# A change to a kernel

A Trainium2 kernel in raw Bass. Each change is traced through the code before it is run; then its result is given, and at the end why.

## The inputs

From the reference program:

~~~python
kernel_name = 'mk_adj_ffn_d1_adj_r2_2a3826'
~~~

The reference program's inputs, by name, type and shape:

~~~text
x: float32 [64, 128, 128]
adj: int32 [64, 128, 128]
L0_gnn_W_msg: float32 [128, 128]
L0_gnn_W_upd: float32 [128, 128]
L0_gnn_bias: float32 [128]
L0_ffn_Wr: float32 [128, 8]
L0_ffn_br: float32 [8]
L0_ffn_ln_g: float32 [8, 128]
L0_ffn_ln_b: float32 [8, 128]
L0_ffn_W1: float32 [8, 128, 512]
L0_ffn_b1: float32 [8, 512]
L0_ffn_W2: float32 [8, 512, 128]
L0_ffn_b2: float32 [8, 128]
~~~

## The kernel

This version passes the check below. Parts that the changes do not touch are left out, as marked.

~~~python
import numpy as np
import concourse.bass as bass
from concourse import mybir
from contextlib import ExitStack
F32, F16, BF16, I32 = mybir.dt.float32, mybir.dt.float16, mybir.dt.bfloat16, mybir.dt.int32
ALU = mybir.AluOpType
ACT = mybir.ActivationFunctionType
AX = mybir.AxisListType
P = 128
B, N, D = 64, 128, 128
E, H = 8, 512
C = H // P
TOKENS = B * N
EPS = 1e-5
G = 8
HG = G // 2
STEPS = B // G
PAIRS = [(a, b) for a in range(E) for b in range(a + 1, E)]
NP = len(PAIRS)
SEG = TOKENS + P
PAD_SEG = NP * SEG
TILES = TOKENS // P + NP - 1
RING = 8
MU, RS, WA, WB, TOK, ROW = D, D + 1, D + 2, D + 3, D + 4, D + 8
BIG = -3.0e38
class Done:
    def __init__(self, engine, sem):
        self.engine, self.sem, self.base, self.n = engine, sem, 0, 0
    def __call__(self, instruction):
        instruction.then_inc(self.sem, 1)
        self.n += 1
        return self.base + self.n
    def wait(self, mark):
        self.engine.wait_ge(self.sem, mark)
    def rebase(self, base):
        self.base, self.n = base, 0
def moe_gnn(nc, x, adj, W_msg, W_upd, bias, Wr, br, ln_g, ln_b, W1, b1, W2, b2, out):
    ctx = ExitStack()
    with ctx:
        def sb(name, shape, dt):
            return ctx.enter_context(nc.sbuf_tensor(name, shape, dt))
        def sem(name):
            return ctx.enter_context(nc.semaphore(name))
        rows = nc.dram_tensor("rows", (PAD_SEG + P, ROW), F32, kind="Internal").ap()
# ... lines 45 to 56 left out
        padrow = sb("padrow", [P, ROW], F32)
        wr = sb("wr", [P, E], F32)
        brb = sb("brb", [P, E], F32)
        wgnn = sb("wgnn", [P, 2 * D], F32)
        bias_rows = sb("bias_rows", [3, 2, D], F32)
        bias_rest = sb("bias_rest", [3, 2, D], F32)
        bias_part = sb("bias_part", [3, 3, 2, D], BF16)
        bias3 = sb("bias3", [3, 2, D], BF16)
        sel3 = sb("sel3", [3, 3], F32)
        w1f = sb("w1f", [P, E, H], F32)
        w2f = sb("w2f", [P, E, C, D], F32)
        w1h = [sb(f"w1h{c}", [P, E, P], F16) for c in range(C)]
        w1l = [sb(f"w1l{c}", [P, E, P], F16) for c in range(C)]
        w2h = [sb(f"w2h{c}", [P, E, D], F16) for c in range(C)]
        w2l = [sb(f"w2l{c}", [P, E, D], F16) for c in range(C)]
        b1c = [sb(f"b1c{c}", [P, E], F32) for c in range(C)]
        small_rows = sb("small_rows", [2 * E + E * C, P], F32)
        small_cols = sb("small_cols", [P, 2 * E + E * C], F32)
        b2row = sb("b2row", [2, E, D], F32)
        b2s = sb("b2s", [E, D], F32)
        b2sc = sb("b2sc", [2, E, D], F32)
        b2hi = sb("b2hi", [2, E, D], F16)
        b2t = sb("b2t", [P, E, D], F16)
        b2hi32 = sb("b2hi32", [2, E, D], F32)
        halfsel = sb("halfsel", [2, 1], F32)
        ones2 = sb("ones2", [P, P], F16)
        b1s = sb("b1s", [P, C, E], F32)
        gsc = sb("gsc", [P, E], F32)
        amax = sb("amax", [P, 4], F32)
        amax_all = sb("amax_all", [P, 4], F32)
        amw = sb("amw", [P, E], F32)
        sc = sb("sc", [P, 16], F32)
        X = sb("X", [P, 3, G, D], F32)
        ADJ = sb("ADJ", [P, 2, G, N], I32)
        AF = sb("AF", [P, 2, G, N], F32)
        XN = sb("XN", [P, 2, G, D], F32)
        XNT = sb("XNT", [P, 2, HG * P], F32)
        UH = sb("UH", [P, G, 2 * D + 1], F32)
        T = sb("T", [P, 2, HG, D], F32)
        SR = sb("SR", [P, 4, G, ROW], F32)
        XT = sb("XT", [P, G, D], F32)
        XTT = sb("XTT", [P, 2, HG * P], F32)
        st1 = sb("st1", [P, G, 6], F32)
        mv1 = sb("mv1", [P, G, 2], F32)
        ve1 = sb("ve1", [P, G], F32)
        nm1 = sb("nm1", [P, 2, G], F32)
        r1 = sb("r1", [P, G], F32)
        st2 = sb("st2", [P, G, 6], F32)
        mv2 = sb("mv2", [P, G, 2], F32)
        nm2 = sb("nm2", [P, 2, G], F32)
        ve2 = sb("ve2", [P, 2, G], F32)
        r2 = sb("r2", [P, 2, G], F32)
        dg = sb("dg", [P, 4, G], F32)
        L = sb("L", [P, 4, G, E], F32)
        rt = sb("rt", [P, 20, G], F32)
        oh = sb("oh", [P, G, NP], BF16)
        carry = sb("carry", [P, NP], BF16)
        csum = sb("csum", [P, NP], BF16)
# ... lines 115 to 126 left out
        R = sb("R", [P, RING, ROW], F32)
# ... lines 128 to 135 left out
        bank = [ctx.enter_context(nc.psum_tensor(f"bank{i}", [P, 512], F32)) for i in range(8)]
        consts = sem("consts")
        gnn_w = sem("gnn_w")
        ffn_w = sem("ffn_w")
        w1_in, w2_in = sem("w1_in"), sem("w2_in")
        x_in = [sem(f"x_in{i}") for i in range(3)]
        adj_in = [sem(f"adj_in{i}") for i in range(2)]
        dve = sem("dve_done")
        setup_pe = sem("setup_pe")
        cols_ready, scales_ready = sem("cols_ready"), sem("scales_ready")
        w1_scaled, high_ready = sem("w1_scaled"), sem("high_ready")
        amax_in = sem("amax_in")
# ... lines 148 to 162 left out
        tab_ready, fill_ready, padded = sem("tab_ready"), sem("fill_ready"), sem("padded")
        weights_ready = sem("weights_ready")
        r_in = [sem(f"r_in{i}") for i in range(RING)]
        xs_ready, xtb_done, xh_ready, xl_ready = sem("xs_ready"), sem("xtb_done"), sem("xh_ready"), sem("xl_ready")
# ... lines 167 to 171 left out
        N_GNN_W = 8
        N_FFN_W = 3
        def wait_alone(eng, semaphore, value):
            eng.wait_ge(semaphore, value)
            eng.sem_inc(passed, 1)
        def live(j, lag, n):
            return not isinstance(j, int) or 0 <= j - lag < n
        def late(j, k):
            return not isinstance(j, int) or j - k >= 0
        def stage_a(step):
            for j in range(-2, STEPS + 2):
                step(j)
        def group(n):
            return 0 <= n < STEPS
        UH_BANK = (2, 0, 1, 2)
        def messages_of(g):
            return bank[3 + g // 3][:, g % 3 * (D + 1):(g % 3 + 1) * (D + 1)]
        B_FIRST = RING
        B_LAST = B_FIRST + (TILES - 3 - B_FIRST) // RING * RING
        def near(t, th, q, k):
            return t + k, th + (q + k) // RING, (q + k) % RING
        B_BLOCK = RING // 2
        B_SURE = TOKENS // P // RING * RING
        BLOCKS = list(range(B_SURE, B_LAST + 1, B_BLOCK))
        def needed(eng, t):
            used = nc.values_load(tiles_used[0:1, 0:1], engines=[eng.engine], min_val=0, max_val=TILES,
                                  skip_runtime_bounds_check_because="TILES is the most tiles that there can be")
            return eng.If(used > t - 3)
# ... lines 200 to 219 left out
        def pad_tails(eng, first, last):
            eng.wait_ge(fill_ready, 1)
            for p in range(first, last, 4):
                ends = nc.values_load_multi_w_load_instructions(
                    fill[0:1, p:p + 4], engines=[eng.engine], min_val=0, max_val=PAD_SEG - P,
                    skip_runtime_bounds_check_because="a segment holds all tokens and a tile more")[1]
                for at in ends:
                    eng.dma_start(rows[bass.ds(at, P), :], padrow[:, :]).then_inc(padded, 16)
        def load_experts(eng, t, n):
            return nc.values_load_multi_w_load_instructions(
                experts[0:1, bass.ds(t, 1), 0:n].rearrange("o t f -> o (t f)"), engines=[eng.engine], min_val=0,
                max_val=E - 1, skip_runtime_bounds_check_because="an expert's index times 0 or 1")[1]
        @block.sync
        def _(sp):
# ... lines 234 to 249 left out
            def load_rows(t, th, q):
                at = nc.values_load(tile_row[0:1, bass.ds(t, 1)], engines=[sp.engine], min_val=0, max_val=PAD_SEG,
                                    skip_runtime_bounds_check_because="a segment's row or that of the padding")
                if late(t, RING):
                    wait_alone(sp, stored[q], 16 * th)
                sp.dma_start(R[:, q], rows[bass.ds(at, P), :]).then_inc(r_in[q], 16)
            def step(t, th, q):
                if live(t, -3, TILES):
                    load_rows(*near(t, th, q, 3))
# ... lines 259 to 261 left out
            def all_stored(tiles):
                for q in range(min(RING, tiles)):
                    sp.wait_ge(stored[q], 16 * len(range(q, tiles, RING)))
# ... lines 265 to 269 left out
        def _(pool):
            n = [0]
            def const(instruction):
                instruction.then_inc(consts, 1)
                n[0] += 1
            def settle():
                pool.wait_ge(consts, n[0])
            const(pool.memset(ident[:], 0.0))
            const(pool.memset(nhalf[:], -0.5))
            const(pool.iota(tcol[:], pattern=[[0, 1]], base=0, channel_multiplier=1,
                            allow_small_or_imprecise_dtypes=True))
            const(pool.memset(ones_b[:], 1.0))
            const(pool.memset(UH[:, :, 2 * D:], 1.0))
# ... lines 283 to 286 left out
            def deviations(n):
                pool.wait_ge(ve1_ready, 2 * (n + 1))
                if n >= 1:
                    pool.wait_ge(xn_ready, G * n)
                pool.tensor_tensor(r1[:], ve1[:], nhalf[:, 0:G], ALU.pow).then_inc(r1_ready, 1)
                pool.wait_ge(r1_ready, 2 * n + 1)
                pool.tensor_tensor(nm1[:, 1], nm1[:, 0], r1[:], ALU.mult).then_inc(r1_ready, 1)
# ... lines 294 to 299 left out
            const(pool.memset(ones2[:], 0.0))
            const(pool.memset(amax[:], 0.0))
            settle()
            const(pool.affine_select(out=tri[:], in_=tri[:], compare_op=ALU.is_ge, fill=0.0, base=-1,
                                     pattern=[[1, P]], channel_multiplier=-1))
            const(pool.iota(rev[:], pattern=[[0, G], [-1, E]], base=E, channel_multiplier=0,
                            allow_small_or_imprecise_dtypes=True))
            off = 0
            for a in range(E - 1):
                k = E - 1 - a
                const(pool.iota(keys[:, :, off:off + k], pattern=[[0, G], [-1, k]],
                                base=E * (E - a) + E - (a + 1), channel_multiplier=0,
                                allow_small_or_imprecise_dtypes=True))
                const(pool.iota(exp_a[:, off:off + k], pattern=[[0, k]], base=a, channel_multiplier=0,
                                allow_small_or_imprecise_dtypes=True))
                const(pool.iota(exp_b[:, off:off + k], pattern=[[1, k]], base=a + 1, channel_multiplier=0,
                                allow_small_or_imprecise_dtypes=True))
                off += k
            const(pool.iota(rowb[:], pattern=[[0, G], [SEG, NP]], base=0, channel_multiplier=0,
                            allow_small_or_imprecise_dtypes=True))
            const(pool.iota(halfsel[:], pattern=[[0, 1]], base=0, channel_multiplier=1,
                            allow_small_or_imprecise_dtypes=True))
            const(pool.iota(tok[:], pattern=[[P, G]], base=0, channel_multiplier=1,
                            allow_small_or_imprecise_dtypes=True))
            const(pool.iota(padrow[:, TOK:TOK + 1].bitcast(I32), pattern=[[0, 1]], base=TOKENS,
                            channel_multiplier=0))
            assert n[0] == N_CONSTS, n[0]
            def scatter(n, graphs):
                if graphs[0] == 0:
                    pool.wait_ge(pos_ready, n + 1)
                for g in graphs:
                    pool.indirect_dma_start(rows[:, :], bass.IndirectOffsetOnAxis(ap=pos[:, n % 2, g:g + 1], axis=0),
                                            SR[:, n % 4, g, :], None).then_inc(scattered[n % 4], 16)
            def step(j):
# ... lines 334 to 348 left out
                if j == 0:
                    pool.wait_ge(amax_in, 1)
                    pool.partition_all_reduce(amax_all[:], amax[:], P, RMAX).then_inc(amax_out, 1)
            stage_a(step)
            def normal(t, th, q):
                wait_alone(pool, r_in[q], 16 * (th + 1))
                if late(t, 2):
                    wait_alone(pool, xtb_done, t - 1)
                pool.tensor_scalar(xs[:, q % 2], R[:, q, 0:D], R[:, q, MU:MU + 1], R[:, q, RS:RS + 1], ALU.subtract,
                                   ALU.mult).then_inc(xs_ready, 1)
            def store(t, th, q):
                wait_alone(pool, o_ready, t + 1)
                pool.indirect_dma_start(
                    out[:, :], bass.IndirectOffsetOnAxis(ap=R[:, q, TOK:TOK + 1].bitcast(I32), axis=0),
                    o[:, q, :], None, bounds_check=TOKENS - 1, oob_is_err=False).then_inc(stored[q], 16)
            def tile(t, th, q):
                if isinstance(t, int) and t == 0:
                    for s in range(3):
                        normal(s, 0, s)
                if live(t, -3, TILES):
                    normal(*near(t, th, q, 3))
                if live(t, 2, TILES):
                    store(*near(t, th, q, -2))
            stage_b(pool, tile, TILES + 2)
        @block.scalar
        def _(act):
            act.dma_start(wgnn[:, 0:D], W_upd).then_inc(gnn_w, 16)
            act.dma_start(wgnn[:, D:], W_msg).then_inc(gnn_w, 16)
            act.dma_start(b2s[:], b2).then_inc(gnn_w, 16)
            for g in range(2):
                act.dma_start(bias_rows[:, g, :], bias.rearrange("(o d) -> o d", o=1).partition_broadcast(3))\
                    .then_inc(gnn_w, 16)
            act.dma_start(wr[:], Wr).then_inc(gnn_w, 16)
            act.dma_start(brb[:], br.rearrange("(o e) -> o e", o=1).partition_broadcast(P)).then_inc(gnn_w, 16)
            act.dma_start(b2row[:], b2.rearrange("(o e) d -> o e d", o=1).partition_broadcast(2)).then_inc(gnn_w, 16)
            act.wait_ge(consts, N_EARLY)
            nc.scalar.activation(warm[:], nhalf[:, 0:1], ACT.Exp)
            act.dma_start(small_rows[0:E, :], ln_g).then_inc(ffn_w, 16)
            act.dma_start(small_rows[E:2 * E, :], ln_b).then_inc(ffn_w, 16)
            act.dma_start(small_rows[2 * E:, :], b1.rearrange("e (c p) -> (e c) p", p=P)).then_inc(ffn_w, 16)
            act.dma_start(w1f[:], W1.rearrange("e d h -> d e h")).then_inc(w1_in, 16)
            for e in range(2):
                act.dma_start(w2f[:, e * 4:(e + 1) * 4], W2[e * 4:(e + 1) * 4].rearrange("e (c p) d -> p e c d", p=P))\
                    .then_inc(w2_in, 16)
            def step(j):
                m = j + 1
                if group(m):
                    for h in range(2):
                        act.wait_ge(xnt_done, 2 * m + h + 1)
                        nc.scalar.activation(XNT[:, h], bank[h][:], ACT.Copy).then_inc(xnt_ready, 1)
                for k in range(2 * (j - 1), min(2 * j, E + 2 * C)) if j >= 1 else ():
                    c = k % C
                    if k == 0:
                        act.wait_ge(scales_ready, 1)
                    if k < E:
                        nc.scalar.activation(w1f[:, k], w1f[:, k], ACT.Copy, scale=gsc[:, k:k + 1])\
                            .then_inc(w1_scaled, 1)
                    elif k < E + C:
                        nc.scalar.activation(w2h[c][:], w2f[:, :, c], ACT.Copy, scale=sc[:, 4:5])\
                            .then_inc(high_ready, 1)
                    else:
                        act.wait_ge(w1_scaled, E)
                        nc.scalar.activation(w1h[c][:], w1f[:, :, c * P:(c + 1) * P], ACT.Copy).then_inc(high_ready, 1)
                if group(m):
                    for k in range(4):
                        act.wait_ge(uh_done, 4 * m + k + 1)
                        if m >= 1:
                            act.wait_ge(msg_used, G * m)
                        nc.scalar.activation(UH[:, 2 * k:2 * k + 2, 0:2 * D],
                                             bank[UH_BANK[k]][:].rearrange("p (g d) -> p g d", g=2), ACT.Copy)\
                            .then_inc(uh_ready, 1)
                if group(j + 2):
                    n = j + 2
                    act.wait_ge(adj_in[n % 2], 16 * (n // 2 + 1))
                    if n >= 2:
                        act.wait_ge(msg_done, 3 * (n - 1))
                    nc.scalar.activation(AF[:, n % 2], ADJ[:, n % 2], ACT.Copy).then_inc(adj_f32, 1)
                if group(j):
                    act.wait_ge(r2_ready, 3 * j + 2)
                    if j >= 1:
                        act.wait_ge(xt_done, 2 * j)
                    for g in range(G):
                        nc.scalar.activation(XT[:, g], SR[:, j % 4, g, 0:D], ACT.Identity, bias=nm2[:, 1, g:g + 1],
# ... lines 432 to 434 left out
                    nc.scalar.activation(rt[:, 7], rt[:, 6], ACT.Exp).then_inc(ex_ready, 1)
                if group(j):
                    for h in range(2):
                        act.wait_ge(xt_done, 2 * j + h + 1)
                        nc.scalar.activation(XTT[:, h], bank[h][:], ACT.Copy).then_inc(xtt_ready, 1)
                if group(j + 2):
                    act.wait_ge(r1_ready, 2 * (n + 1))
                    if n >= 2:
                        act.wait_ge(xnt_done, 2 * (n - 1))
                    for g in range(G):
                        nc.scalar.activation(XN[:, n % 2, g], X[:, n % 3, g], ACT.Identity, bias=nm1[:, 1, g:g + 1],
                                             scale=r1[:, g:g + 1]).then_inc(xn_ready, 1)
            stage_a(step)
            nc.scalar.activation(warm[:], nhalf[:, 0:1], ACT.Gelu)
            pad_tails(act, NP // 2 // 4 * 4, NP)
            def tile(t, th, q):
                def high(t, q):
                    act.wait_ge(xtb_done, t + 1)
                    nc.scalar.activation(xh[:, q], bank[6 + q % 2][:, 0:P], ACT.Copy).then_inc(xh_ready, 1)
                def gelu(t, q, k, ex):
                    u = 2 * t + k
                    z = 2 * (q % 2) + k
                    wait_alone(act, z_done, u + 1)
                    for c in range(C):
                        nc.scalar.activation(gl[:, z, c * P:(c + 1) * P], bank[z][:, c * P:(c + 1) * P], ACT.Gelu,
                                             bias=b1c[c][:, bass.ds(ex, 1)], scale=sc[:, 2:3])\
                            .then_inc(g_ready, 1)
                if isinstance(t, int) and t == 0:
                    act.wait_ge(weights_ready, 1 + 2 * C)
                    act.wait_ge(tab_ready, 8)
                    high(0, 0)
                if live(t, -1, TILES):
                    high(t + 1, (q + 1) % RING)
                if live(t, 0, TILES):
                    ex = load_experts(act, t, 2)
                    for c in range(C):
                        for k in range(2):
                            act.lower_ap(b1c[c][:, bass.ds(ex[k], 1)])
                    gelu(t, q, 0, ex[0])
                if live(t, 0, TILES):
                    gelu(t, q, 1, ex[1])
            stage_b(act, tile, TILES)
        @block.tensor
        def _(pe):
            mm = nc.tensor.matmul
            pe.wait_ge(consts, N_EARLY)
            def small_columns():
                ns = 2 * E + E * C
                pe.wait_ge(ffn_w, 16 * N_FFN_W)
                nc.tensor.transpose(bank[7][:, 0:ns], small_rows[:, :], ident[0:ns, 0:ns]).then_inc(setup_pe, 1)
            def beta_products():
                pe.wait_ge(cols_ready, 1)
                pe.wait_ge(w1_in, 16)
                for e in range(E):
                    for c in range(C):
                        mm(bank[7][:, c * E + e:c * E + e + 1], w1f[:, e, c * P:(c + 1) * P],
                           small_cols[:, E + e:E + e + 1], start=True, stop=True).then_inc(setup_pe, 1)
            def messages(m):
                if m >= 1:
                    pe.wait_ge(uh_ready, 4 * m)
                for h in range(2):
                    pe.wait_ge(xn_ready, G * m + HG * (h + 1))
                    for g in range(HG):
                        last = nc.tensor.transpose(bank[h][:, g * P:(g + 1) * P], XN[:, m % 2, h * HG + g, :], ident[:])
                    last.then_inc(xnt_done, 1)
                if m == 0:
                    pe.wait_ge(gnn_w, 16 * N_GNN_W)
                    pe.wait_ge(bias_ready, 1)
                for k in range(4):
                    pe.wait_ge(xnt_ready, 2 * m + k // 2 + 1)
                    if k == 3:
                        pe.wait_ge(uh_ready, 4 * m + 1)
                    to = bank[UH_BANK[k]]
                    for g in range(2):
                        at = (2 * k + g) % HG * P
                        mm(to[:, g * 2 * D:(g + 1) * 2 * D], XNT[:, k // 2, at:at + P], wgnn[:], start=(g == 0),
                           stop=False)
                    mm(to[:].rearrange("p (g d) -> p g d", g=2)[:, :, 0:D], ones_b[0:3, :], bias3[:], start=False,
                       stop=True).then_inc(uh_done, 1)
                pe.wait_ge(adj_f32, m + 1)
                if m >= 1:
                    pe.wait_ge(msg_used, G * m)
                for g in range(G):
                    pe.wait_ge(uh_ready, 4 * m + g // 2 + 1)
                    last = mm(messages_of(g), AF[:, m % 2, g, :], UH[:, g, D:], start=True, stop=True)
                    if g % 3 == 2 or g == G - 1:
                        last.then_inc(msg_done, 1)
            def logits(j):
# ... lines 523 to 531 left out
                for h in range(2):
# ... lines 533 to 535 left out
                    for g in range(HG):
                        gg = h * HG + g
                        last = mm(bank[6][:, gg * E:(gg + 1) * E], XTT[:, h, g * P:(g + 1) * P], wr[:],
                                  start=True, stop=True)
                    last.then_inc(lg_done, 1)
            def ranks(n):
                pe.wait_ge(oh_ready, n + 1)
                if n >= 1:
                    pe.wait_ge(pos_ready, n)
                mm(bank[7][:, 0:G * NP], tri[:], oh[:].rearrange("p g n -> p (g n)"), start=True, stop=False)
                for k in range(1, G):
                    mm(bank[7][:, k * NP:G * NP], ones_b[:], oh[:, 0:G - k].rearrange("p g n -> p (g n)"),
                       start=False, stop=False)
                mm(bank[7][:, 0:G * NP].rearrange("p (g n) -> p g n", g=G), ones_b[:],
                   carry[:].unsqueeze(1).to_broadcast([P, G, NP]), start=False, stop=True).then_inc(rank_done, 1)
            def totals():
                pe.wait_ge(oh_ready, STEPS)
                pe.wait_ge(lg_used, STEPS)
                for g in range(G):
                    mm(bank[6][:, 0:NP], ones_b[:], oh[:, g], start=(g == 0), stop=False)
                mm(bank[6][:, 0:NP], ones_b[:], carry[:], start=False, stop=True).then_inc(total_done, 1)
            def step(j):
                if j == STEPS + 1:
                    totals()
                if group(j - 2):
                    ranks(j - 2)
                if group(j - 1):
                    logits(j - 1)
                if group(j + 1):
                    messages(j + 1)
                if j == -1:
                    small_columns()
                if j == 0:
                    beta_products()
            stage_a(step)
            pe.wait_ge(fld_ready, 1)
            for f in range(3):
                mm(bank[5][0:1, f * P:(f + 1) * P], fld[:, f:f + 1], ident[:], start=True, stop=True)\
                    .then_inc(fld_row, 1)
            pe.wait_ge(weights_ready, 1 + 2 * C)
            pe.wait_ge(tab_ready, 8)
            def turn(t, q):
                pe.wait_ge(xs_ready, t + 1)
                nc.tensor.transpose(bank[6 + q % 2][:, 0:P], xs[:, q % 2, :], ident[:]).then_inc(xtb_done, 1)
            def up(t, q, k, ex):
                z = 2 * (q % 2) + k
                if k == 0:
                    pe.wait_ge(xl_ready, t + 1)
                for c in range(C):
                    zz = bank[z][:, c * P:(c + 1) * P]
                    wh = w1h[c][:, bass.ds(ex, 1), :]
                    mm(zz, wh, xh[:, q], start=True, stop=False)
                    mm(zz, wh, xl[:, q], start=False, stop=False)
                    last = mm(zz, w1l[c][:, bass.ds(ex, 1), :], xh[:, q], start=False, stop=True)
                last.then_inc(z_done, 1)
            def down(t, q, k, ex):
                u, z = 2 * t + k, 2 * (q % 2) + k
                pe.wait_ge(h_ready, 2 * (u + 1))
                y = bank[4 + q % 2][:, k * D:(k + 1) * D]
                mm(y, ones2[:], b2t[:, bass.ds(ex, 1), :], start=True, stop=False)
                for c in range(C):
                    mm(y, hh[:, z, c * P:(c + 1) * P], w2h[c][:, bass.ds(ex, 1), :], start=False, stop=False)
                    mm(y, hh[:, z, c * P:(c + 1) * P], w2l[c][:, bass.ds(ex, 1), :], start=False, stop=False)
                    last = mm(y, hl[:, z, c * P:(c + 1) * P], w2h[c][:, bass.ds(ex, 1), :], start=False,
                              stop=(c == C - 1))
                last.then_inc(y_done, 1)
            def addresses_up(ex):
                for c in range(C):
                    for w in (w1h, w1l):
                        pe.lower_ap(w[c][:, bass.ds(ex, 1), :], for_matmul_weights=True)
            def addresses_down(ex):
                pe.lower_ap(b2t[:, bass.ds(ex, 1), :])
                for c in range(C):
                    for w in (w2h, w2l):
                        pe.lower_ap(w[c][:, bass.ds(ex, 1), :])
# ... lines 611 to 631 left out
        def _(v):
            ts, tt, stt = nc.vector.tensor_scalar, nc.vector.tensor_tensor, nc.vector.scalar_tensor_tensor
            done = Done(v, dve)
            def bias_parts():
                v.wait_ge(consts, N_EARLY)
                for k in range(3):
                    done(ts(sel3[:, k:k + 1], tcol[0:3, :], float(k), None, ALU.is_equal))
                v.wait_ge(gnn_w, 16 * N_GNN_W)
                rest = bias_rows
                for k in range(3):
                    m = done(nc.vector.tensor_copy(bias_part[:, k], rest[:]))
                    done.wait(m)
                    if k < 2:
                        m = done(tt(bias_rest[:], rest[:], bias_part[:, k], ALU.subtract))
                        rest = bias_rest
                        done.wait(m)
                m = done(ts(bias3[:], bias_part[:, 0], sel3[:, 0:1], None, ALU.mult))
                done.wait(m)
                m = done(stt(bias3[:], bias_part[:, 1], sel3[:, 1:2], bias3[:], ALU.mult, ALU.add))
                done.wait(m)
                stt(bias3[:], bias_part[:, 2], sel3[:, 2:3], bias3[:], ALU.mult, ALU.add).then_inc(bias_ready, 1)
            def columns():
                v.wait_ge(setup_pe, 1)
                nc.vector.tensor_copy(small_cols[:], bank[7][:, 0:2 * E + E * C]).then_inc(cols_ready, 1)
            def scales():
                v.wait_ge(w2_in, 32)
                v.wait_ge(gnn_w, 16 * N_GNN_W)
                done(nc.vector.tensor_reduce(amax[:, 1:2], w2f[:].rearrange("p e c d -> p (e c d)"), AX.X, ALU.max,
                                             apply_absolute_value=True))
                done(nc.vector.tensor_reduce(amax[0:E, 3:4], b2s[:], AX.X, ALU.max, apply_absolute_value=True))
                v.wait_ge(cols_ready, 1)
                done(tt(amw[:], amw[:], small_cols[:, 0:E], ALU.mult))
                v.wait_ge(setup_pe, 1 + E * C)
                mb = done(tt(b1s[:], bank[7][:, 0:E * C].rearrange("p (c e) -> p c e", c=C),
                             small_cols[:, 2 * E:].rearrange("p (e c) -> p c e", c=C), ALU.add))
                done.wait(mb)
                for c in range(C):
                    done(nc.vector.tensor_copy(b1c[c][:], b1s[:, c]))
                done(nc.vector.tensor_reduce(amax[:, 2:3], b1s[:].rearrange("p c e -> p (c e)"), AX.X, ALU.max,
                                             apply_absolute_value=True))
                nc.vector.tensor_reduce(amax[:, 0:1], amw[:], AX.X, ALU.max, apply_absolute_value=True)\
                    .then_inc(amax_in, 1)
                v.wait_ge(amax_out, 1)
                m = done(ts(sc[:, 0:1], amax_all[:, 0:1], 1e-30, None, ALU.max))
                m = done(tt(sc[:, 1:2], amax_all[:, 1:2], amax_all[:, 3:4], ALU.max))
                done.wait(m)
                done(ts(sc[:, 1:2], sc[:, 1:2], 1e-30, None, ALU.max))
                m = done(stt(sc[:, 7:8], sc[:, 0:1], float(D), amax_all[:, 2:3], ALU.mult, ALU.add))
                done.wait(m)
                m = done(ts(sc[:, 8:9], sc[:, 7:8], 1.0, None, ALU.max))
                done.wait(m)
                done(ts(sc[:, 9:10].bitcast(I32), sc[:, 0:1].bitcast(I32), 0x7F800000, None, ALU.bitwise_and))
                done(ts(sc[:, 10:11].bitcast(I32), sc[:, 1:2].bitcast(I32), 0x7F800000, None, ALU.bitwise_and))
                m = done(ts(sc[:, 11:12].bitcast(I32), sc[:, 8:9].bitcast(I32), 0x7F800000, None, ALU.bitwise_and))
                done.wait(m)
                m = done(nc.vector.reciprocal(sc[:, 12:15], sc[:, 9:12]))
                done.wait(m)
                done(ts(sc[:, 2:3], sc[:, 9:10], 2.0 ** -9, None, ALU.mult))
                done(ts(sc[:, 3:4], sc[:, 12:13], 2.0 ** 9, None, ALU.mult))
                done(ts(sc[:, 4:5], sc[:, 13:14], 2.0 ** 9, None, ALU.mult))
                done(ts(sc[:, 5:6], sc[:, 14:15], 2.0 ** 14, None, ALU.mult))
                m = done(tt(sc[:, 6:7], sc[:, 10:11], sc[:, 11:12], ALU.mult))
                done.wait(m)
                done(ts(sc[:, 6:7], sc[:, 6:7], 2.0 ** -23, None, ALU.mult))
                ts(gsc[:], small_cols[:, 0:E], sc[:, 3:4], None, ALU.mult).then_inc(scales_ready, 1)
            def b2_rows():
                done(ts(b2sc[:], b2row[:], sc[0:2, 4:5], None, ALU.mult))
                m = done(ts(ones2[0:2, :], ident[0:2, :], 0.0, sc[0:2, 5:6], ALU.mult, ALU.add))
                done.wait(m)
                m = done(nc.vector.tensor_copy(b2hi[:], b2sc[:]))
                done.wait(m)
                m = done(tt(b2hi32[:], b2sc[:], b2hi[:], ALU.subtract))
                done.wait(m)
                m = done(tt(b2hi32[:], b2hi32[:], b2hi[:], ALU.subtract))
                done.wait(m)
                stt(b2t[0:2].rearrange("p e d -> p (e d)"), b2hi32[:].rearrange("p e d -> p (e d)"), halfsel[:, 0:1],
                    b2hi[:].rearrange("p e d -> p (e d)"), ALU.mult, ALU.add)\
                    .then_inc(weights_ready, 1)
            def low_halves(c):
                v.wait_ge(high_ready, C + c + 1)
                tt(w1l[c][:], w1f[:, :, c * P:(c + 1) * P], w1h[c][:], ALU.subtract).then_inc(weights_ready, 1)
                stt(w2l[c][:], w2f[:, :, c], sc[:, 4:5], w2h[c][:], ALU.mult, ALU.subtract)\
                    .then_inc(weights_ready, 1)
            l, q1, o1_, q2 = (L[:, i] for i in range(4))
            m1, k1, m2, k2, hi, key, gap, ex, den, w1_, w2_, sw, dw, sdw, lo = (rt[:, i] for i in range(15))
            shape = [P, G, E]
            def wide(a):
                return a.unsqueeze(2).to_broadcast(shape)
            class Statistics:
                def __init__(self, rows_of, st, mv):
                    self.rows_of, self.st, self.mv, self.marks = rows_of, st, mv, []
                def one(self):
                    k = len(self.marks)
                    if k < G:
                        self.marks.append(done(nc.vector.bn_stats(self.st[:, k], self.rows_of(k))))
                    elif k < 2 * G:
                        done.wait(self.marks[k - G])
                        self.marks.append(done(nc.vector.bn_aggr(self.mv[:, k - G], self.st[:, k - G])))
                def rest(self):
                    while len(self.marks) < 2 * G:
                        self.one()
                    return self.marks[-1]
            def residual(j):
# ... lines 735 to 740 left out
                done.wait(m)
                m = done(ts(dg[:, 0], dg[:, 3], 1.0, None, ALU.max))
                done.wait(m)
                m = done(nc.vector.reciprocal(dg[:, 1], dg[:, 0]))
                done.wait(m)
                stt(dg[:, 2], dg[:, 3], 0.0, dg[:, 1], ALU.is_gt, ALU.mult).then_inc(deg_ready, 1)
                v.wait_ge(deg_ready, j + 1)
                for g in range(G):
                    stt(T[:, g // HG, g % HG], messages_of(g)[:, 0:D], dg[:, 2, g:g + 1], UH[:, g, 0:D],
                        ALU.mult, ALU.add).then_inc(msg_used, 1)
                if j >= 4:
                    v.wait_ge(scattered[j % 4], 16 * G * (j // 4))
                for h in range(2):
                    v.wait_ge(msg_used, HG * (2 * j + h + 1))
                    stt(SR[:, j % 4, h * HG:(h + 1) * HG, 0:D], T[:, h], 0.0, X[:, j % 3, h * HG:(h + 1) * HG],
                        ALU.max, ALU.add).then_inc(x2_ready, 1)
                v.wait_ge(x2_ready, 2 * (j + 1))
            def places(n, stats):
# ... lines 759 to 761 left out
                v.wait_ge(rank_done, n + 1)
                with nc.allow_low_precision(reason="whole numbers of at most 256"):
                    mc = done(nc.vector.tensor_reduce(csum[:], oh[:].rearrange("p g n -> p n g"), AX.X, ALU.add))
                mr = done(tt(rk[:], bank[7][:, 0:G * NP].rearrange("p (g n) -> p g n", g=G), rowb[:], ALU.add))
                done.wait(m)
# ... lines 767 to 772 left out
                done.wait(m)
                m = done(ts(w1_, w1_, sc[:, 6:7], None, ALU.mult))
                stats.one()
                done.wait(m)
# ... lines 777 to 783 left out
                m = done(tt(sdw, sw, dw, ALU.mult))
                mt = done(ts(tok[:], tok[:], float(G * N), None, ALU.add))
                stats.one()
                done.wait(m)
# ... lines 788 to 792 left out
                with nc.allow_low_precision(reason="sums of whole numbers below 2**24"):
                    nc.vector.tensor_reduce(pos[:, n % 2], rk[:], AX.X, ALU.add).then_inc(pos_ready, 1)
            def route(n, stats):
                v.wait_ge(lg_done, 2 * (n + 1))
# ... lines 797 to 799 left out
                v.wait_ge(lg_used, n + 1)
                m = done(nc.vector.tensor_reduce(m1, l, AX.X, ALU.max))
                stats.one()
                done.wait(m)
# ... lines 804 to 808 left out
                done.wait(m)
                m = done(nc.vector.tensor_reduce(k1, q1, AX.X, ALU.max))
                stats.one()
                done.wait(m)
                m = done(tt(o1_, rev[:], wide(k1), ALU.is_equal))
                stats.one()
                done.wait(m)
                m = done(stt(q2, o1_, BIG, l, ALU.mult, ALU.add))
                stats.one()
                done.wait(m)
                m = done(nc.vector.tensor_reduce(m2, q2, AX.X, ALU.max))
                stats.one()
                done.wait(m)
# ... lines 822 to 827 left out
                done.wait(m)
                m = done(nc.vector.tensor_reduce(k2, q1, AX.X, ALU.max))
                stats.one()
                done.wait(m)
                done(tt(lo, k1, k2, ALU.min))
                m = done(tt(hi, k1, k2, ALU.max))
                done(tt(sw, k2, k1, ALU.is_gt))
                done.wait(m)
                m = done(stt(key, hi, float(E), lo, ALU.mult, ALU.add))
                stats.one()
                done.wait(m)
                tt(oh[:], keys[:], key.unsqueeze(2).to_broadcast([P, G, NP]), ALU.is_equal).then_inc(oh_ready, 1)
            def tails():
                v.wait_ge(total_done, 1)
                m = done(nc.vector.tensor_copy(cntf[:], bank[6][:, 0:NP]))
                done(ts(cnti[:], bank[6][:, 0:NP], float(P - 1), None, ALU.add))
                done.wait(m)
                tt(fill[:], cntf[0:1], rowb[0:1, 0], ALU.add).then_inc(fill_ready, 1)
            class Nothing:
                def one(self):
                    pass
            def step(j):
# ... lines 850 to 853 left out
                if group(j):
# ... lines 855 to 860 left out
                    v.wait_ge(ve2_ready, 3 * j + 1)
                    stt(ve2[:, 1], ve2[:, 0], EPS, mv2[:, :, 1], ALU.mult, ALU.add).then_inc(ve2_ready, 1)
                if group(j + 2):
                    n = j + 2
# ... lines 865 to 885 left out
                if j == -1:
                    v.wait_ge(consts, N_CONSTS)
                    v.wait_ge(w1_in, 16)
                    done(nc.vector.tensor_reduce(amw[:], w1f[:], AX.X, ALU.max, apply_absolute_value=True))
                    columns()
                if j == 0:
# ... lines 892 to 902 left out
            a, s = 0, 1
            while s < NP:
                done(tt(inc[:, 1 - a, s:], inc[:, a, s:], inc[:, a, :NP - s], ALU.add))
                m = done(nc.vector.tensor_copy(inc[:, 1 - a, :s], inc[:, a, :s]))
                done.wait(m)
                a, s = 1 - a, 2 * s
            last = inc[:, a]
            m = done(tt(tw[:, 0], last, ntf[:], ALU.subtract))
            done.wait(m)
            done(ts(tw[:, 1], tw[:, 0], tcol[:, 0:1], None, ALU.is_le))
            m = done(ts(tw[:, 2], last, tcol[:, 0:1], None, ALU.is_gt))
            done.wait(m)
            m = done(tt(tw[:, 1], tw[:, 1], tw[:, 2], ALU.mult))
            m = done(ts(tw[:, 3], tw[:, 0], tcol[:, 0:1], -float(P), ALU.subtract, ALU.mult))
            done.wait(m)
            m = done(tt(tw[:, 3], tw[:, 3], rowb[:, 0], ALU.add))
            done.wait(m)
            m = done(ts(tw[:, 3], tw[:, 3], float(PAD_SEG), None, ALU.subtract))
            done.wait(m)
            m = done(tt(tw[:, 3], tw[:, 3], tw[:, 1], ALU.mult))
            done(tt(tw[:, 0], exp_a[:], tw[:, 1], ALU.mult))
            m = done(tt(tw[:, 2], exp_b[:], tw[:, 1], ALU.mult))
            done.wait(m)
            done(nc.vector.tensor_reduce(fld[:, 0:1], tw[:, 0], AX.X, ALU.add))
            done(nc.vector.tensor_reduce(fld[:, 1:2], tw[:, 2], AX.X, ALU.add))
            m = done(nc.vector.tensor_reduce(fld[:, 2:3], tw[:, 3], AX.X, ALU.add))
            done.wait(m)
            ts(fld[:, 2:3], fld[:, 2:3], float(PAD_SEG), None, ALU.add).then_inc(fld_ready, 1)
            b2_rows()
            low_halves(2)
            low_halves(3)
            v.wait_ge(fld_row, 3)
            for k in range(2):
                nc.vector.tensor_copy(experts[:, :, k], bank[5][0:1, k * P:(k + 1) * P]).then_inc(tab_ready, 1)
                back = 1 if k == 0 else 2
                nc.vector.tensor_copy(experts[:, back:, 3 - k], bank[5][0:1, k * P:(k + 1) * P - back])\
                    .then_inc(tab_ready, 1)
            nc.vector.memset(experts[:, 0, 3:4], 0).then_inc(tab_ready, 1)
            nc.vector.memset(experts[:, 0:2, 2:3], 0).then_inc(tab_ready, 1)
            nc.vector.tensor_copy(tiles_used[:], last[0:1, NP - 1:NP]).then_inc(tab_ready, 1)
            nc.vector.tensor_copy(tile_row[:], bank[5][0:1, 2 * P:3 * P]).then_inc(tab_ready, 1)
            def low(t, q):
                v.wait_ge(xh_ready, t + 1)
                tt(xl[:, q], bank[6 + q % 2][:, 0:P], xh[:, q], ALU.subtract).then_inc(xl_ready, 1)
            def high_half(t, q, k):
                u, z = 2 * t + k, 2 * (q % 2) + k
                v.wait_ge(g_ready, C * (u + 1))
                ts(hh[:, z], gl[:, z], sc[:, 5:6], None, ALU.mult).then_inc(h_ready, 1)
            def low_half(t, q, k):
                u, z = 2 * t + k, 2 * (q % 2) + k
                v.wait_ge(h_ready, 2 * u + 1)
                stt(hl[:, z], gl[:, z], sc[:, 5:6], hh[:, z], ALU.mult, ALU.subtract).then_inc(h_ready, 1)
            def combine_a(t, th, q):
                v.wait_ge(y_done, 2 * (t + 1))
                done(stt(o1[:, q % 2], bank[4 + q % 2][:, 0:D], R[:, q, WA:WA + 1], R[:, q, 0:D], ALU.mult,
                         ALU.add))
            def combine_b(t, th, q, a_done):
                done.wait(a_done)
                stt(o[:, q], bank[4 + q % 2][:, D:2 * D], R[:, q, WB:WB + 1], o1[:, q % 2], ALU.mult, ALU.add)\
                    .then_inc(o_ready, 1)
            def tile(t, th, q):
# ... lines 964 to 981 left out
            def rebase_b(i):
                done.rebase(before_b + RING * i - 2)
            stage_b(v, tile, TILES + 2, rebase_b)
N_CONSTS = 11 + 3 + 3 * (E - 1) + 5
N_EARLY = 6
RMAX = bass.bass_isa.ReduceOp.max
_INS = ["x", "adj", "L0_gnn_W_msg", "L0_gnn_W_upd", "L0_gnn_bias", "L0_ffn_Wr", "L0_ffn_br", "L0_ffn_ln_g",
        "L0_ffn_ln_b", "L0_ffn_W1", "L0_ffn_b1", "L0_ffn_W2", "L0_ffn_b2"]
def kernel(**inputs):
# ... lines 991 to 995 left out
    for name in _INS:
        a = _np.ascontiguousarray(inputs[name])
        arrays[f"in_{name}"] = a
        args.append(nc.dram_tensor(f"in_{name}", a.shape, mybir.dt.from_np(a.dtype), kind="ExternalInput").ap())
    out = nc.dram_tensor("out_rows", (TOKENS, D), F32, kind="ExternalOutput").ap()
# ... lines 1001 to 1004 left out
~~~

## The check

Each version is built for the chip and then run in the instruction-level simulator with its race detector on. The run must end, and the outputs must be finite and agree with the reference within bounds. A version can fail by a data race, a semaphore race, a deadlock, NaN or inf, wrong values, a read of memory that it has not written, or a refusal by the build. The simulator fills memory that was never written with NaN and refuses most reads of bytes that still belong to an earlier tile.

## Change 1, to the kernel above

~~~diff
--- before.py
+++ after.py
@@ -82,8 +82,8 @@
         ones2 = sb("ones2", [P, P], F16)
         b1s = sb("b1s", [P, C, E], F32)
         gsc = sb("gsc", [P, E], F32)
-        amax = sb("amax", [P, 4], F32)
-        amax_all = sb("amax_all", [P, 4], F32)
+        amax = sb("amax", [P, 6], F32)
+        amax_all = sb("amax_all", [P, 6], F32)
         amw = sb("amw", [P, E], F32)
         sc = sb("sc", [P, 16], F32)
         X = sb("X", [P, 3, G, D], F32)
@@ -460,7 +460,7 @@
                                              bias=b1c[c][:, bass.ds(ex, 1)], scale=sc[:, 2:3])\
                             .then_inc(g_ready, 1)
                 if isinstance(t, int) and t == 0:
-                    act.wait_ge(weights_ready, 1 + 2 * C)
+                    act.wait_ge(weights_ready, 1 + 3 * C)
                     act.wait_ge(tab_ready, 8)
                     high(0, 0)
                 if live(t, -1, TILES):
@@ -482,13 +482,11 @@
                 ns = 2 * E + E * C
                 pe.wait_ge(ffn_w, 16 * N_FFN_W)
                 nc.tensor.transpose(bank[7][:, 0:ns], small_rows[:, :], ident[0:ns, 0:ns]).then_inc(setup_pe, 1)
-            def beta_products():
-                pe.wait_ge(cols_ready, 1)
-                pe.wait_ge(w1_in, 16)
-                for e in range(E):
-                    for c in range(C):
-                        mm(bank[7][:, c * E + e:c * E + e + 1], w1f[:, e, c * P:(c + 1) * P],
-                           small_cols[:, E + e:E + e + 1], start=True, stop=True).then_inc(setup_pe, 1)
+            def beta_products(e):
+                for c in range(C):
+                    at = G * E + c * E + e
+                    mm(bank[6][:, at:at + 1], w1f[:, e, c * P:(c + 1) * P], small_cols[:, E + e:E + e + 1],
+                       start=True, stop=True).then_inc(setup_pe, 1)
             def messages(m):
                 if m >= 1:
                     pe.wait_ge(uh_ready, 4 * m)
@@ -565,14 +563,12 @@
                     messages(j + 1)
                 if j == -1:
                     small_columns()
-                if j == 0:
-                    beta_products()
             stage_a(step)
             pe.wait_ge(fld_ready, 1)
             for f in range(3):
                 mm(bank[5][0:1, f * P:(f + 1) * P], fld[:, f:f + 1], ident[:], start=True, stop=True)\
                     .then_inc(fld_row, 1)
-            pe.wait_ge(weights_ready, 1 + 2 * C)
+            pe.wait_ge(weights_ready, 1 + 3 * C)
             pe.wait_ge(tab_ready, 8)
             def turn(t, q):
                 pe.wait_ge(xs_ready, t + 1)
@@ -660,15 +656,13 @@
                                              apply_absolute_value=True))
                 done(nc.vector.tensor_reduce(amax[0:E, 3:4], b2s[:], AX.X, ALU.max, apply_absolute_value=True))
                 v.wait_ge(cols_ready, 1)
-                done(tt(amw[:], amw[:], small_cols[:, 0:E], ALU.mult))
-                v.wait_ge(setup_pe, 1 + E * C)
-                mb = done(tt(b1s[:], bank[7][:, 0:E * C].rearrange("p (c e) -> p c e", c=C),
-                             small_cols[:, 2 * E:].rearrange("p (e c) -> p c e", c=C), ALU.add))
-                done.wait(mb)
-                for c in range(C):
-                    done(nc.vector.tensor_copy(b1c[c][:], b1s[:, c]))
-                done(nc.vector.tensor_reduce(amax[:, 2:3], b1s[:].rearrange("p c e -> p (c e)"), AX.X, ALU.max,
+                done(nc.vector.tensor_reduce(amax[:, 5:6], amw[:], AX.X, ALU.max))
+                m = done(tt(amw[:], amw[:], small_cols[:, 0:E], ALU.mult))
+                done(nc.vector.tensor_reduce(amax[:, 4:5], small_cols[:, E:2 * E], AX.X, ALU.max,
                                              apply_absolute_value=True))
+                done(nc.vector.tensor_reduce(amax[:, 2:3], small_cols[:, 2 * E:], AX.X, ALU.max,
+                                             apply_absolute_value=True))
+                done.wait(m)
                 nc.vector.tensor_reduce(amax[:, 0:1], amw[:], AX.X, ALU.max, apply_absolute_value=True)\
                     .then_inc(amax_in, 1)
                 v.wait_ge(amax_out, 1)
@@ -677,6 +671,9 @@
                 done.wait(m)
                 done(ts(sc[:, 1:2], sc[:, 1:2], 1e-30, None, ALU.max))
                 m = done(stt(sc[:, 7:8], sc[:, 0:1], float(D), amax_all[:, 2:3], ALU.mult, ALU.add))
+                m = done(stt(sc[:, 8:9], amax_all[:, 4:5], float(D), amax_all[:, 5:6], ALU.mult, ALU.mult))
+                done.wait(m)
+                m = done(tt(sc[:, 7:8], sc[:, 7:8], sc[:, 8:9], ALU.add))
                 done.wait(m)
                 m = done(ts(sc[:, 8:9], sc[:, 7:8], 1.0, None, ALU.max))
                 done.wait(m)
@@ -694,6 +691,13 @@
                 done.wait(m)
                 done(ts(sc[:, 6:7], sc[:, 6:7], 2.0 ** -23, None, ALU.mult))
                 ts(gsc[:], small_cols[:, 0:E], sc[:, 3:4], None, ALU.mult).then_inc(scales_ready, 1)
+            def b1_columns():
+                v.wait_ge(setup_pe, 1 + E * C)
+                m = done(tt(b1s[:], bank[6][:, G * E:G * E + E * C].rearrange("p (c e) -> p c e", c=C),
+                            small_cols[:, 2 * E:].rearrange("p (e c) -> p c e", c=C), ALU.add))
+                done.wait(m)
+                for c in range(C):
+                    nc.vector.tensor_copy(b1c[c][:], b1s[:, c]).then_inc(weights_ready, 1)
             def b2_rows():
                 done(ts(b2sc[:], b2row[:], sc[0:2, 4:5], None, ALU.mult))
                 m = done(ts(ones2[0:2, :], ident[0:2, :], 0.0, sc[0:2, 5:6], ALU.mult, ALU.add))
@@ -928,6 +932,7 @@
             m = done(nc.vector.tensor_reduce(fld[:, 2:3], tw[:, 3], AX.X, ALU.add))
             done.wait(m)
             ts(fld[:, 2:3], fld[:, 2:3], float(PAD_SEG), None, ALU.add).then_inc(fld_ready, 1)
+            b1_columns()
             b2_rows()
             low_halves(2)
             low_halves(3)
~~~

### Trace

1. The hunks in order.
 - `amax`, `amax_all`: 4 to 6 fp32 columns in SBUF.
 - Scalar engine: its wait on `weights_ready` goes from `1 + 2 * C` = 9 to `1 + 3 * C` = 13.
 - `beta_products` gains a parameter `e`, loses its loop over experts and its waits on `cols_ready` and `w1_in`, and targets `bank[6]` columns from `G * E` instead of `bank[7]`; it still increments `setup_pe`.
 - Tensor `step`: `if j == 0: beta_products()` is removed.
 - Tensor engine's wait on `weights_ready`: 9 to 13.
 - `scales`: the `b1s`/`b1c` block and its wait on `setup_pe` go; new reductions into `amax` columns 5, 4 and 2.
 - `scales`: a bound through `sc[:, 8:9]` is added to `sc[:, 7:8]`.
 - New `b1_columns`: waits on `setup_pe`, reads `bank[6]`, writes `b1s` and `b1c`, increments `weights_ready`.
 - Its call goes in after the `fld_ready` increment, before `b2_rows()`.

2. The wider `amax`. Does any column reach the all-reduce unwritten? `pool.memset(amax[:], 0.0)` covers all six columns. Vector then writes columns 1, 3 (rows 0 to 7), 5, 4, 2 and 0. `amax_all[:]` is written whole by `partition_all_reduce`, with matching shapes. The growth is 16 bytes per partition. The vector reductions precede the one that raises `amax_in`, on a queue that the Trainium skill calls strict FIFO, and Pool waits for `amax_in`. Every byte has a writer.

3. The order inside `scales`. `amax[:, 5:6]` is reduced from `amw` before `tt(amw, amw, small_cols)` overwrites it, and the product's own reader of `amw` follows `done.wait(m)`. `small_cols` is gated by `v.wait_ge(cols_ready, 1)`. The initial fill of `amw` is issued at `j == -1` with `columns()` after it, so the waits on `setup_pe` and `cols_ready` lie between that fill and these reads.

4. The new bound. `sc[:, 7:8]` and then `sc[:, 8:9]` are written; `done.wait(m)` waits for the second mark, which is the higher count. The `tt` that adds them is followed by the existing wait before `sc[:, 8:9]` is rewritten from `sc[:, 7:8]`. The operands are [P, 1] fp32 in SBUF, two tensors and an immediate, the same form as the neighbouring `stt`. Numerically the bound is |b1| plus D·max|gamma·W1| plus D·max|beta|·max|W1|, which is not below the true size of the folded bias. It closes as finite and conservative.

5. The count on `weights_ready`. `b1_columns` contributes C = 4, `b2_rows` 1, and `low_halves` 2 for each of four values of `c`, hence 8, if each is called once (calls for 2 and 3 are printed; those for 0 and 1 must come before, as the old total of 9 requires). The sum is 13 = `1 + 3 * C`. The constant agrees, provided that every contributor runs to its end.

6. Columns of `bank[6]`. Logits use `gg * E` for gg 0 to 7, so columns 0 to 63. The new products would use 64 + c·8 + e, 64 to 95, and `b1_columns` reads 64 to 95. `totals` uses columns 0 to 27 with `start=(g == 0)`, which clears bits of the bank but not its data, as the Trainium skill's PSUM page states. The ranges are disjoint and within 512 columns, so the layout itself is sound.

7. Who calls `beta_products(e)`? The old printed call took no argument and stood in tensor `step` under `if j == 0`; the diff deletes it. No added line in any hunk contains a call. Could a call sit in the left-out lines of `logits`, 523 to 531 or 533 to 535? Those lines are not altered by any hunk, and before the change the function accepted no argument, so an unchanged call `beta_products(e)` there would have raised an error in the passing version; an unchanged `beta_products()` would raise one now. The hunk offsets also add up: -2 after the definition, -4 after the `step` hunk, -6, -3, +4, matching the headers 563, 656, 671, 691 and 932. Hence the function is defined and never issued.

8. The semaphore `setup_pe` by hand. `small_columns` at `j == -1` ends in one transpose with `.then_inc(setup_pe, 1)`: value 1. In the old code 8·4 = 32 products brought it to 33. Now nothing else printed increments it, so it stays at 1. `columns()` needs only 1 and passes, so `cols_ready`, `amax_in`, `amax_out` and `scales_ready` all come through and stage A can proceed.

9. The waiter. After `fld_ready` is raised, Vector enters `b1_columns`: `v.wait_ge(setup_pe, 1 + E * C)` asks for 33 and finds 1. Vector stops there on every schedule. `b2_rows()`, `low_halves(2)`, `low_halves(3)` and the `tab_ready` increments are behind it on the same engine. `weights_ready` can then hold at most the early `low_halves` contributions, at most 4, against 13. The tensor engine gets past its `fld_row` products and blocks at `pe.wait_ge(weights_ready, 1 + 3 * C)`; the scalar engine blocks at its own 13; no later instruction of theirs raises `setup_pe`.

10. Could another failure come first? The read of `bank[6]` columns 64 to 95, which nobody writes, lies behind the blocked wait and is never reached. The waits removed from `beta_products` (`cols_ready`, `w1_in`) guard nothing that is issued now. Stage A keeps its printed waits, with unseen parts left out.

11. Weighing. The scale arithmetic, the counts and the bank layout hold. The certain fault is a wait for 33 on a semaphore whose only remaining increment makes it 1, independent of timing. The forecast is that Vector waits for ever at the head of `b1_columns` and the run ends in a deadlock.

Verdict before the run: it deadlocks (chance of passing: 3 in 100).

### Result

The version deadlocked.

~~~text
DeadlockException: Deadlock detected!
simulate(): machine quiescent with 17 timeline(s) still parked — deadlock:
  core 0 I-1036: parked on SemWait { wait: SyncWait { sync_type: semaphore, id: 155, ant_name: Some("r_in0"), wait_mode: sem_ge_imm, wait_value: Some(16), wait_reg: None }, receive_overhead_ns: 8 }
  core 0 I-176: parked on SemWait { wait: SyncWait { sync_type: semaphore, id: 151, ant_name: Some("tab_ready"), wait_mode: sem_ge_imm, wait_value: Some(8), wait_reg: None }, receive_overhead_ns: 0 }
  core 0 I-1919: parked on SemWait { wait: SyncWait { sync_type: semaphore, id: 154, ant_name: Some("weights_ready"), wait_mode: sem_ge_imm, wait_value: Some(13), wait_reg: None }, receive_overhead_ns: 4 }
  core 0 I-3906: parked on SemWait { wait: SyncWait { sync_type: semaphore, id: 154, ant_name: Some("weights_ready"), wait_mode: sem_ge_imm, wait_value: Some(13), wait_reg: None }, receive_overhead_ns: 12 }
  core 0 I-9569: parked on SemWait { wait: SyncWait { sync_type: semaphore, id: 111, ant_name: Some("setup_pe"), wait_mode: sem_ge_imm, wait_value: Some(33), wait_reg: None }, receive_overhead_ns: 7 }
[cut]
~~~

## Trying a fix

Steps 7 to 9 found it: I-9569 is parked on `setup_pe` for 33 behind the uncalled `beta_products(e)`; both `weights_ready` waits for 13 follow. The message is cut. Eight calls are needed, after `cols_ready` and `w1_in`, before each `w1f[:, e]` is scaled, while `bank[6]` awaits its logits.

~~~diff
--- before.py
+++ after.py
@@ -532,4 +532,9 @@
                     if j >= 1:
                         pe.wait_ge(lg_used, j)
+                    if 2 * j + h < E:
+                        if j == 0 and h == 0:
+                            pe.wait_ge(cols_ready, 1)
+                            pe.wait_ge(w1_in, 16)
+                        beta_products(2 * j + h)
                     for g in range(HG):
                         gg = h * HG + g
~~~

Steps 1 to 4 of the tensor engine issue two experts each, so `setup_pe` reaches 1 + 32 = 33. The scalar engine scales the same two experts only after the `xnt_done` of `messages(j + 1)`, queued behind the products. `lg_done` for the second half follows them, so the logits' reader stays apart. The risk is the left-out lines: the `lg_used` wait likely precedes the insertion. A smaller one is a numeric bound not yet exercised. Chance of passing: 88 in 100.

The patched version passed the check.

The run confirms the patch, which cures the fault: the products are issued, two experts in each of four steps, and Vector's wait ends. It adds no wait beyond the two that the change had removed, and gives up no part of the change. The wait on `lg_used` is no guess: the patch's own context lines show `pe.wait_ge(lg_used, j)` ahead of the inserted lines. What stays left out is the place in `route` where Vector reads the logits and `lg_used` is raised, so that the reader stays apart rests partly on lines that are not printed. The patched version was not run on a chip.

## Why change 1 failed

The rule comes from the code: a wait for a count ends only if the instructions still issued supply it. Before the change, `if j == 0: beta_products()` supplied 32 products, and `scales` waited for them before raising `scales_ready`, which kept the in-place scaling of `w1f` behind them. A chip would hang as well: the Trainium skill's page "Debugging Trainium Hangs" lists unsatisfiable semaphore waits as a cause.

The trace in hindsight. The forecast was right, and steps 7 to 9 decided it. Two sentences are false as written. Step 6's "The ranges are disjoint" holds only for the products' columns 64 to 95: the columns 0 to 27 of `totals` lie inside the logits' 0 to 63, and `totals` first waits for `lg_used`. The other is step 10's "Stage A keeps its printed waits". The `cols_ready` and `w1_in` waits left the tensor engine's stage A with the call, and `scales`, whose `scales_ready` the scalar engine's stage A needs, lost its wait on `setup_pe`. The verdict rests on neither sentence.

The hunk offsets and the total 4 + 1 + 8 = 13 recount correctly. Steps 5 and 9 rest on left-out calls of `low_halves` for 0 and 1; step 7 reasons about left-out lines of `logits`, and the result settles its doubt. Step 10 does not mention that `scales` also lost the order between the products and the scaling of `w1f`; with no product issued, that had no effect. In the patched version the order matters again, and it comes from the `xnt_done` increments queued behind the products.

To carry over. When a change gives a helper a new parameter and moves its consumer, look for the new call and count the semaphore increments still issued against the consumer's wait. When the call returns, check that any in-place overwrite of its operands still waits for it.
